# A change to a kernel

A Trainium2 kernel in raw Bass. Each change is traced through the code before it is run; then its result is given, and at the end why.

## The inputs

From the reference program:

~~~python
kernel_name = 'mk_decoder_postln_d1_seqx_r8_835e7f'
~~~

The reference program's inputs, by name, type and shape:

~~~text
x: float32 [8, 256, 128]
ctx_1024: float32 [8, 256, 128]
mask_BxS2_bf1: bool [8, 256]
L0_attn_w_in: float32 [384, 128]
L0_attn_w_out: float32 [128, 128]
L0_attn_beta: float32 [16, 11]
L0_xattn_Wq: float32 [128, 128]
L0_xattn_bq: float32 [128]
L0_xattn_Wk: float32 [128, 128]
L0_xattn_bk: float32 [128]
L0_xattn_Wv: float32 [128, 128]
L0_xattn_bv: float32 [128]
L0_xattn_Wp: float32 [128, 128]
L0_xattn_bp: float32 [128]
L0_ffn_Wr: float32 [128, 8]
L0_ffn_W1: float32 [8, 128, 512]
L0_ffn_W3: float32 [8, 128, 512]
L0_ffn_W2: float32 [8, 512, 128]
~~~

## The kernel

This version passes the check below. Parts that the changes do not touch are left out, as marked.

~~~python
from contextlib import ExitStack
import numpy as np
import concourse.bass as bass
from concourse import mybir
ALU = mybir.AluOpType
ACT = mybir.ActivationFunctionType
AX = mybir.AxisListType
F32 = mybir.dt.float32
BF16 = mybir.dt.bfloat16
U32 = mybir.dt.uint32
U8 = mybir.dt.uint8
P = 128
NB, S, D = 8, 256, 128
T = NB * S
NT = S // P
H, DH = 16, 8
M = 11
SC = float(np.float32(DH ** -0.5))
E, K, F = 8, 2, 512
CAP = 640
CT = CAP // P
FT = F // P
HALF = CAP // 2
ROW = D + 2
NROWS = E * CAP
EPS = 1e-5
CLAMP = 10000.0
FAR = 1.0e6
NOWHERE = 1 << 20
MASKED = 1.0e30
NSLOT = 8
QK_BUFS = 3
X_BUFS = 4
R2 = float(np.sqrt(2.0))
Q_PART = (0, 0, 0, 1, 1, 2)
K_PART = (0, 1, 2, 0, 1, 0)
MASK_ROW = 6 * DH
MAX_ROW = MASK_ROW + 1
C_ID, C_COS, C_SIN, C_TRI, C_BLK, C_SGN, C_IOTA, C_SGNC = 0, 128, 384, 640, 768, 800, 928, 960
NCONST = 961
W_Q, W_KV, W_O, W_XQ, W_XQR, W_XK, W_XKR, W_XV, W_XP = (128 * i for i in (0, 1, 3, 4, 5, 6, 7, 8, 9))
NWA = 128 * 11
# ... lines 43 to 59 left out
def build(nc, x_d, ctx_d, mrow_d, mcol_d, beta_d, wa_d, bias_d, brow_d, wr_d, w1_d, w3_d, w2_d, const_d, dest_d,
          rows_d, out_d):
    ctx = ExitStack()
    with ctx:
        def sb(name, shape, dt=F32):
            return ctx.enter_context(nc.sbuf_tensor(name, shape, dt))
        def sem(name):
            return ctx.enter_context(nc.semaphore(name))
        def dram(name, shape, dt=F32):
            return nc.dram_tensor(name, shape, dt, kind="Internal").ap()
# ... lines 70 to 72 left out
        banks = [ctx.enter_context(nc.psum_tensor(f"bank{i}", [P, 512], F32)) for i in range(2)]
        pairs = [ctx.enter_context(nc.psum_tensor(f"pair{i}", [P, 1024], F32)) for i in range(3)]
        BK = [banks[0][:, :], banks[1][:, :]] + [pairs[i // 2][:, 512 * (i % 2):512 * (i % 2) + 512] for i in range(6)]
# ... lines 76 to 145 left out
        ohsum = sb("ohsum", [P, E], BF16)
        dv = sb("dv", [P, NT])
        ev = sb("ev", [P, NT])
        ev1 = sb("ev1", [P, NT])
        pm = sb("pm", [P, NT * K, E])
        pos = sb("pos", [P, NT * K])
        over = sb("over", [P, NT * K])
        slf = sb("slf", [P, NT * K])
        slot = [sb(f"slot{i}", [P, NT * K], U32) for i in range(2)]
        xp = [sb(f"xp{i}", [P, NT, K, ROW]) for i in range(2)]
        def carve(tile, at, n):
            return tile[:, :, :, :].rearrange("p a b c -> p (a b c)")[:, at:at + n]
        xe = [carve(feat[i], 0, CT * ROW).rearrange("p (c r) -> p c r", c=CT) for i in range(2)]
        xeT = [carve(feat[i], 700, CAP) for i in range(2)]
        hid = [carve(feat[i], 1400, FT * CAP).rearrange("p (f c) -> p f c", f=FT) for i in range(2)]
        ye = [carve(feat[i], 4000, CT * D).rearrange("p (c d) -> p c d", c=CT) for i in range(2)]
        sil = [carve(feat[i], 4700, HALF) for i in range(2)]
        w2 = [carve(feat[i], 5100, F).rearrange("p (f d) -> p f d", f=FT) for i in range(2)]
        w1 = [wbd[i][:, 0:4, :].rearrange("p m n -> p (m n)") for i in range(2)]
        w3 = [wbd[i][:, 4:8, :].rearrange("p m n -> p (m n)") for i in range(2)]
        def spare(tile, at):
            f32 = tile[:, :, :].rearrange("p h s -> p (h s)").bitcast(F32)
            return f32[:, at * 4 * D:(at + 1) * 4 * D].rearrange("p (t d) -> p t d", d=D)
        yl = [[spare(qb[0], 2 * i + k) for k in range(K)] for i in range(2)]
        fin = [spare(qb[1], i) for i in range(2)]
        st6d = sb("st6d", [P, 16, 6])
        mvd = sb("mvd", [P, 16, 2])
        ved = sb("ved", [P, 16])
        rstdd = sb("rstdd", [P, 16])
        names = {}
        def s_(name):
            if name not in names:
                names[name] = sem(name)
            return names[name]
        par = lambda b: b % 2
        A_STEPS = range(-2, NB + 1)
        block = ctx.enter_context(nc.Block())
        @block.sync
        def _(sp):
            def load_x(b):
                if b >= X_BUFS:
                    sp.wait_ge(s_("x1_sum"), b - X_BUFS + 1)
                sp.dma_start(xin[b % X_BUFS][:, :, :], x_d[b * S:(b + 1) * S, :].rearrange("(t p) d -> p t d", p=P)) \
                    .then_inc(s_(f"x_in{b % X_BUFS}"), 16)
            def load_c(b):
                if b >= 2:
                    sp.wait_ge(s_("cT_mm"), b - 1)
                sp.dma_start(cin[par(b)][:, :, :], ctx_d[b * S:(b + 1) * S, :].rearrange("(t p) d -> p t d", p=P)) \
                    .then_inc(s_(f"c_in{par(b)}"), 16)
            def store_parts(b):
                sp.wait_ge(s_("rope_hi"), b + 1)
                sp.wait_ge(s_("rope_mid"), b + 1)
                sp.wait_ge(s_("rope_lo"), b + 1)
                sp.dma_start(parts_d[:, b], parts[par(b)][:, :, :, :]).then_inc(s_(f"parts_out{par(b)}"), 16)
            load_x(0)
            sp.dma_start(cn[:, :], const_d).then_inc(s_("const_in"), 16)
            sp.dma_start(wa[:, :], wa_d).then_inc(s_("wa_in"), 16)
            load_x(1)
            for tile, src in ((bias, bias_d), (brow, brow_d), (betas, beta_d), (mrow8, mrow_d), (mcol8, mcol_d),
                              (wr, wr_d)):
                sp.dma_start(tile[:, :], src).then_inc(s_("small_in"), 16)
            sp.dma_start(dest[:, :, :, :].rearrange("p b t k -> p (b t k)"), dest_d).then_inc(s_("small_in"), 16)
            load_x(2)
            load_x(3)
            load_c(0)
            load_c(1)
            sp.wait_ge(s_("zrow_set"), 2)
            for i in range(NROWS // (P * 4)):
                sp.dma_start(xe_d[i * 4 * P:(i + 1) * 4 * P, :].rearrange("(p r) n -> p (r n)", p=P), zrow[:, :]) \
                    .then_inc(s_("xe_cleared"), 16)
            for i in range(K * T // (P * 4)):
                sp.dma_start(yb_d[i * 4 * P:(i + 1) * 4 * P, :].rearrange("(p r) n -> p r n", p=P),
                             zrow[:, :].rearrange("p (r n) -> p r n", r=4)[:, :, 0:D]).then_inc(s_("y_cleared"), 16)
            sp.wait_ge(s_("qk_cleared"), 2 * QK_BUFS)
            for i in range(QK_BUFS):
                sp.dma_start(qb[i][MASK_ROW:MASK_ROW + 1, :, :].rearrange("p h s -> p (h s)"), rows_d[0:1, :]) \
                    .then_inc(s_("qk_rows"), 16)
                sp.dma_start(kb[i][MAX_ROW:MAX_ROW + 3, :, :].rearrange("p h s -> p (h s)"), rows_d[0:3, :]) \
                    .then_inc(s_("qk_rows"), 16)
            for i in A_STEPS:
                if 0 <= i - 1 < NB:
                    store_parts(i - 1)
                if 4 <= i + 4 < NB:
                    load_x(i + 4)
                if 2 <= i + 1 < NB:
                    load_c(i + 1)
            def pack(b):
                qd, kd = qb[b % QK_BUFS], kb[b % QK_BUFS]
                if b == 0:
                    sp.wait_ge(s_("qk_rows"), 32 * QK_BUFS)
                    sp.wait_ge(s_("maskb_set"), 1)
                if b >= QK_BUFS:
                    sp.wait_ge(s_("e_mm"), NSLOT * (b - QK_BUFS + 1))
                sp.wait_ge(s_(f"parts_out{par(b)}"), 16 * (b // 2 + 1))
                for r in range(6):
                    for which, part, dst in ((0, Q_PART[r], qd), (1, K_PART[r], kd)):
                        src = parts_d[:, b, part, which, :].rearrange("(h d) s -> d h s", d=DH)
                        sp.dma_start(dst[DH * r:DH * r + DH, :, :], src).then_inc(s_(f"packed{b % QK_BUFS}"), 16)
                sp.dma_start(qd[MAX_ROW:MAX_ROW + 3, :, :].rearrange("p h s -> p (h s)"), rows_d[3:6, :]) \
                    .then_inc(s_(f"packed{b % QK_BUFS}"), 16)
                sp.dma_start(kd[MASK_ROW:MASK_ROW + 1, :, :], maskb[b:b + 1, None, :].to_broadcast([1, H, S])) \
                    .then_inc(s_(f"packed{b % QK_BUFS}"), 16)
            def put_max(b):
                sp.wait_ge(s_("mT_ev"), b + 1)
                sp.wait_ge(s_("m_mm"), NSLOT * (b + 1))
                for r in range(3):
                    sp.dma_start(qb[b % QK_BUFS][MAX_ROW + r:MAX_ROW + r + 1, :, :], mT[par(b)][H * r:H * r + H, :]) \
                        .then_inc(s_(f"max_put{b % QK_BUFS}"), 16)
            for b in range(QK_BUFS):
                pack(b)
            for b in range(NB):
                put_max(b)
                if b + QK_BUFS < NB:
                    pack(b + QK_BUFS)
            def load_w(e):
                if e >= 2:
                    sp.wait_ge(s_("ye_mm"), CT * (e - 1))
                sm = s_(f"w_in{par(e)}")
                sp.dma_start(w1[par(e)], w1_d[e]).then_inc(sm, 16)
                sp.dma_start(w3[par(e)], w3_d[e]).then_inc(sm, 16)
                sp.dma_start(w2[par(e)][:, :, :], w2_d[e].rearrange("(f p) d -> p f d", p=P)).then_inc(sm, 16)
            def load_xe(e):
                if e >= 2:
                    sp.wait_ge(s_(f"ye_out{par(e)}"), 16 * CT * (e // 2))
                sp.dma_start(xe[par(e)], xe_d[e * CAP:(e + 1) * CAP, :].rearrange("(c p) r -> p c r", p=P)) \
                    .then_inc(s_(f"xe_in{par(e)}"), 16)
# ... lines 272 to 279 left out
                load_xe(e)
            sp.wait_ge(s_("ye_out0"), 8 * CT * E)
            sp.wait_ge(s_("ye_out1"), 8 * CT * E)
            def load_y(c):
                for k in range(K):
                    r = k * T + c * 4 * P
                    sp.dma_start(yl[par(c)][k][:, :, :], yb_d[r:r + 4 * P, :].rearrange("(t p) d -> p t d", p=P)) \
                        .then_inc(s_(f"y_in{par(c)}"), 16)
            load_y(0)
            load_y(1)
            for c in range(4):
                if c + 2 < 4:
                    sp.wait_ge(s_("y_sum"), c + 1)
                    load_y(c + 2)
            for c in range(4):
                sp.wait_ge(s_("fin_done"), 4 * (c + 1))
                sp.dma_start(out_d[c * 4 * P:(c + 1) * 4 * P, :].rearrange("(t p) d -> p t d", p=P), fin[par(c)][:, :, :]) \
                    .then_inc(s_(f"out_done{par(c)}"), 16)
            sp.wait_ge(s_("out_done0"), 32)
            sp.wait_ge(s_("out_done1"), 32)
            sp.wait_ge(s_("xe_cleared"), 16 * (NROWS // (4 * P)))
            sp.wait_ge(s_("y_cleared"), 16 * (K * T // (4 * P)))
        @block.tensor
        def _(pe):
            b_T, b_Q, b_KV, b_V2, b_ST, b_O, b_R1, b_R2 = BK
            def mm(out, lhsT, rhs, start=True, stop=True):
                return pe.matmul(out, lhsT, rhs, start=start, stop=stop)
            def transposes(i):
                if 0 <= i + 2 < NB:
                    b = i + 2
                    pe.wait_ge(s_(f"x_in{b % X_BUFS}"), 16 * (b // X_BUFS + 1))
                    if b == 0:
                        pe.wait_ge(s_("const_in"), 16)
                    else:
                        pe.wait_ge(s_("xT_ev"), b)
                    if b >= 4:
                        pe.wait_ge(s_("cT_ev"), b - 3)
                    for t in range(NT):
                        ins = pe.transpose(b_T[:, t * P:(t + 1) * P], xin[b % X_BUFS][:, t, :], ident)
                    ins.then_inc(s_("xT_mm"), 1)
                if 0 <= i - 1 < NB:
                    b = i - 1
                    pe.wait_ge(s_(f"c_in{par(b)}"), 16 * (b // 2 + 1))
                    pe.wait_ge(s_("xT_ev"), min(NB, b + 4))
                    if b >= 1:
                        pe.wait_ge(s_("cT_ev"), b)
                    for t in range(NT):
                        ins = pe.transpose(b_T[:, 256 + t * P:256 + (t + 1) * P], cin[par(b)][:, t, :], ident)
                    ins.then_inc(s_("cT_mm"), 1)
                    pe.wait_ge(s_("x1_done"), NT * (b + 1))
                    pe.wait_ge(s_("y_clip"), 2 * min(NB, b + 3))
                    for t in range(NT):
                        ins = pe.transpose(b_Q[:, t * P:(t + 1) * P], xres[:, b, t, :], ident)
                    ins.then_inc(s_("x1T_mm"), 1)
            def out_features(b, ms):
                if ms[0] == 0:
                    pe.wait_ge(s_("wbd_set"), 4 * (b + 1))
                    pe.wait_ge(s_("f_dve"), 4 * (b + 1))
                    pe.wait_ge(s_("f_pool"), 2 * (b + 1))
                    pe.wait_ge(s_("f8"), b + 1)
                    if b >= 1:
                        pe.wait_ge(s_("oT_ev"), b)
                for m in ms:
                    ins = mm(b_O[:, 0:S], wbd[par(b)][:, m, :], feat[par(b)][:, m, 0, :], m == 0, m == M - 1)
                if ms[-1] == M - 1:
                    ins.then_inc(s_("out_mm"), 1)
            def key_value(b):
                pe.wait_ge(s_("f_dve"), 4 * (b + 1))
                pe.wait_ge(s_("f_pool"), 2 * (b + 1))
                pe.wait_ge(s_("f8"), b + 1)
                pe.wait_ge(s_("val_ev"), b + 1)
                if b >= 1:
                    pe.wait_ge(s_("kvt_ev"), b)
                for t in range(NT):
                    for g in range(4):
                        ins = mm(b_ST[32 * g:32 * g + 32, 0:32 * M].rearrange("p (j v) -> p j v", j=M),
                                 val[par(b)][:, t, 32 * g:32 * g + 32],
                                 feat[par(b)][:, :, 1, t * P + 32 * g:t * P + 32 * g + 32], t == 0, t == NT - 1)
                ins.then_inc(s_("kv_mm"), 1)
            def project(b):
                pe.wait_ge(s_("xT_ev"), b + 1)
                if b == 0:
                    pe.wait_ge(s_("wa_in"), 16)
                if b >= 3:
                    pe.wait_ge(s_("x1T_ev"), b - 2)
                if b >= 1:
                    pe.wait_ge(s_("y_clip"), 2 * b)
                    pe.wait_ge(s_("val_ev"), b)
                mm(b_Q[:, 0:S], wa[:, W_Q:W_Q + D], xT[:, :])
                for t in range(NT):
                    ins = mm(b_KV[:, t * 256:(t + 1) * 256], xT[:, t * P:(t + 1) * P], wa[:, W_KV:W_KV + 2 * D])
                ins.then_inc(s_("qkv_mm"), 1)
            def rope_project(b):
                pe.wait_ge(s_("cT_ev"), b + 1)
                pe.wait_ge(s_("x1_sum"), b + 1)
                if b == 0:
                    pe.wait_ge(s_("rot_signs"), 2)
                for t in range(NT):
                    ins = mm(b_V2[:, t * P:(t + 1) * P], cT[:, t * P:(t + 1) * P], wa[:, W_XV:W_XV + D])
                ins.then_inc(s_("v2_mm"), 1)
                if b >= 1:
                    pe.wait_ge(s_("rope_mul"), 4 * b)
                mm(b_R1[:, S:2 * S], wa[:, W_XK:W_XK + D], cT[:, :])
                mm(b_R2[:, S:2 * S], wa[:, W_XKR:W_XKR + D], cT[:, :])
                pe.wait_ge(s_("x1T_ev"), b + 1)
                mm(b_R1[:, 0:S], wa[:, W_XQ:W_XQ + D], x1T[:, :])
                mm(b_R2[:, 0:S], wa[:, W_XQR:W_XQR + D], x1T[:, :]).then_inc(s_("rope_mm"), 1)
            def out_project(b):
                pe.wait_ge(s_("oT_ev"), b + 1)
                if b >= 1:
                    pe.wait_ge(s_("v2_ev"), b)
                for t in range(NT):
                    ins = mm(b_V2[:, t * P:(t + 1) * P], oT[:, t * P:(t + 1) * P], wa[:, W_O:W_O + D])
                ins.then_inc(s_("y_mm"), 1)
            for i in A_STEPS:
                transposes(i)
                if 0 <= i < NB:
                    out_features(i, list(range(0, 5)))
                if 0 <= i + 1 < NB:
                    key_value(i + 1)
                if 0 <= i < NB:
                    out_features(i, list(range(5, M)))
                if 0 <= i + 2 < NB:
                    project(i + 2)
                if 0 <= i - 1 < NB:
                    rope_project(i - 1)
                if 0 <= i < NB:
                    out_project(i)
            od, gb = BK[0], BK[1]
            m_pair, e_pair = pairs[0:2], pairs[2]
            def m_slot(n):
                b, k = divmod(n, NSLOT)
                c, hq = divmod(k, 4)
                if n == 0:
                    pe.wait_ge(s_("rope_mul"), 4 * NB)
                    pe.wait_ge(s_("v2_ev"), NB)
                    pe.wait_ge(s_("x1_sum"), NB)
                if k == 0:
                    pe.wait_ge(s_(f"packed{b % QK_BUFS}"), 16 * 14 * (b // QK_BUFS + 1))
                if n >= 2:
                    pe.wait_ge(s_("max_done"), n - 1)
                for g in range(4):
                    h = 4 * hq + g
                    ins = mm(m_pair[n % 2][:, g * S:(g + 1) * S], qb[b % QK_BUFS][:, h, c * P:(c + 1) * P],
                             kb[b % QK_BUFS][:, h, :])
                ins.then_inc(s_("m_mm"), 1)
            def max_transpose(b):
                pe.wait_ge(s_("nm_done"), b + 1)
                g_free(("mt", b))
                for c in range(NT):
                    ins = pe.transpose(gb[0:3 * H, :].bitcast(BF16)[:, c * P:(c + 1) * P],
                                       nm[:, c, :, :].rearrange("p r h -> p (r h)"), idb[:, :])
                ins.then_inc(s_("mT_mm"), 1)
            def e_slot(n):
                b, k = divmod(n, NSLOT)
                hq, kc = divmod(k, 2)
                if k == 0:
                    pe.wait_ge(s_(f"max_put{b % QK_BUFS}"), 48 * (b // QK_BUFS + 1))
                if n >= 1:
                    pe.wait_ge(s_("exp_done"), n)
                for g in range(4):
                    h = 4 * hq + g
                    ins = mm(e_pair[:, g * S:(g + 1) * S], kb[b % QK_BUFS][:, h, kc * P:(kc + 1) * P],
                             qb[b % QK_BUFS][:, h, :])
                ins.then_inc(s_("e_mm"), 1)
# ... lines 445 to 460 left out
            def g_free(use):
                if last[0] is not None:
                    name, c = last[0]
                    pe.wait_ge(s_(readers[name][0]), readers[name][1] * (c + 1))
                last[0] = use
            def wp(b):
                pe.wait_ge(s_("odn_done"), b + 1)
                g_free(("wp", b))
                for t in range(NT):
                    for tt in range(2):
                        ins = mm(gb[:, t * P:(t + 1) * P], odn[:, tt * S + t * P:tt * S + (t + 1) * P],
                                 wa[:, W_XP + tt * D:W_XP + (tt + 1) * D], tt == 0, tt == 1)
                ins.then_inc(s_("wp_mm"), 1)
            def x2_transpose(b):
                pe.wait_ge(s_("x2_done"), NT * (b + 1))
                g_free(("x2t", b))
                for t in range(NT):
                    ins = pe.transpose(gb[:, t * P:(t + 1) * P], x2[:, b, t, :], ident)
                ins.then_inc(s_("x2T_mm"), 1)
            def logits(b):
                pe.wait_ge(s_("x2T_ev"), b + 1)
                g_free(("log", b))
                for t in range(NT):
                    ins = mm(gb[:, t * E:(t + 1) * E], x2T[:, t * P:(t + 1) * P], wr[:, :])
                ins.then_inc(s_("lg_mm"), 1)
# ... lines 486 to 516 left out
            def xe_transpose(e):
                pe.wait_ge(s_(f"xe_in{par(e)}"), 16 * (e // 2 + 1))
                if e == 0:
                    pe.wait_ge(s_("pm_done"), NB)
                else:
                    pe.wait_ge(s_("xeT_ev"), 2 * e)
                for c in range(CT):
                    ins = pe.transpose(BK[c // 4][:, (c % 4) * P:(c % 4 + 1) * P], xe[par(e)][:, c, 0:D], ident)
                    if c >= 3:
                        ins.then_inc(s_("xeT_mm"), 1)
# ... lines 527 to 529 left out
                        n = (e * FT + f) * 2 + half
                        if f == 0 and half == 0:
                            pe.wait_ge(s_(f"w_in{par(e)}"), 48 * (e // 2 + 1))
                            pe.wait_ge(s_("xeT_ev"), 2 * (e + 1))
                        if n >= 2:
                            pe.wait_ge(s_("hid_done"), n - 1)
                        gu = pairs[n % 2]
                        r = xeT[par(e)][:, half * HALF:(half + 1) * HALF]
                        mm(gu[:, 0:HALF], w1[par(e)][:, f * P:(f + 1) * P], r)
                        mm(gu[:, 512:512 + HALF], w3[par(e)][:, f * P:(f + 1) * P], r).then_inc(s_("gu_mm"), 1)
            def down(e):
                pe.wait_ge(s_("hid_done"), 2 * FT * (e + 1))
                for c in range(CT):
                    if c % 4 == 0 and e >= 1:
                        pe.wait_ge(s_("ye_ev"), CT * e - (1 if c == 0 else 0))
                    o = pairs[2][:, c * P:(c + 1) * P]
                    for f in range(FT):
                        ins = mm(o, hid[par(e)][:, f, c * P:(c + 1) * P], w2[par(e)][:, f, :], f == 0, f == FT - 1)
                    ins.then_inc(s_("ye_mm"), 1)
            xe_transpose(0)
            for e in range(E):
                hidden(e)
                if e + 1 < E:
                    xe_transpose(e + 1)
                down(e)
        @block.scalar
        def _(act):
            b_T, b_Q, b_KV, b_V2, b_ST, b_O, b_R1, b_R2 = BK
            for i in A_STEPS:
                if 0 <= i + 2 < NB:
                    b = i + 2
                    act.wait_ge(s_("xT_mm"), b + 1)
                    if b >= 1:
                        act.wait_ge(s_("qkv_mm"), b)
                    act.copy(xT[:, :], b_T[:, 0:S]).then_inc(s_("xT_ev"), 1)
                if 0 <= i - 1 < NB:
                    b = i - 1
                    act.wait_ge(s_("cT_mm"), b + 1)
                    if b >= 1:
                        act.wait_ge(s_("rope_mm"), b)
                    act.copy(cT[:, :], b_T[:, S:2 * S]).then_inc(s_("cT_ev"), 1)
                    act.wait_ge(s_("x1T_mm"), b + 1)
                    act.copy(x1T[:, :], b_Q[:, 0:S]).then_inc(s_("x1T_ev"), 1)
                if 0 <= i < NB:
                    act.wait_ge(s_("out_mm"), i + 1)
                    if i >= 1:
                        act.wait_ge(s_("y_mm"), i)
                    act.copy(oT[:, :], b_O[:, 0:S]).then_inc(s_("oT_ev"), 1)
                if 0 <= i + 2 < NB:
                    b = i + 2
                    act.wait_ge(s_("qkv_mm"), b + 1)
                    act.wait_ge(s_("y_clip"), 2 * (b + 1))
                    act.copy(val[par(b)][:, :, :],
                             b_KV.rearrange("p (t k n) -> p t k n", t=NT, k=2)[:, :, 1, :]).then_inc(s_("val_ev"), 1)
                    fq = feat[par(b)]
                    act.activation(sq[:, 0, :], fq[:, 1].rearrange("p a s -> p (a s)"), ACT.Square, scale=0.5) \
                        .then_inc(s_("sq2"), 1)
                if 0 <= i - 1 < NB:
                    b = i - 1
                    act.wait_ge(s_("rope_sum"), b + 1)
                    if b >= 2:
                        act.wait_ge(s_(f"parts_out{par(b)}"), 16 * (b // 2))
                    act.copy(parts[par(b)][:, 0], rsum[:, :, :]).then_inc(s_("rope_hi"), 1)
                if 0 <= i + 2 < NB:
                    b = i + 2
                    fq = feat[par(b)]
                    act.wait_ge(s_("t2"), b + 1)
                    act.activation(sq[:, 1, :], fq[:, 2].rearrange("p a s -> p (a s)"), ACT.Square, scale=R2) \
                        .then_inc(s_("sq4"), 1)
                    act.wait_ge(s_("t4"), b + 1)
                    act.activation(fq[:, 8].rearrange("p a s -> p (a s)"), fq[:, 4].rearrange("p a s -> p (a s)"),
                                   ACT.Square, scale=R2).then_inc(s_("f8"), 1)
                if 0 <= i - 1 < NB:
                    b = i - 1
                    act.wait_ge(s_("rope_r"), b + 1)
                    act.copy(parts[par(b)][:, 1], rr[:, :, :]).then_inc(s_("rope_mid"), 1)
                if 0 <= i + 1 < NB:
                    b = i + 1
                    act.wait_ge(s_("w_done"), b + 1)
                    for g in range(4):
                        act.copy(wbd[par(b)][32 * g:32 * g + 32, :, 32 * g:32 * g + 32], wq_[32 * g:32 * g + 32, :, :]) \
                            .then_inc(s_("wbd_set"), 1)
            gb = BK[1]
            for n in range(NSLOT * (NB + 3)):
                b, k = divmod(n, NSLOT)
                if k == 1 and 0 <= b - 1 < NB:
                    c = b - 1
                    act.wait_ge(s_("mT_mm"), c + 1)
                    if c >= QK_BUFS:
                        act.wait_ge(s_(f"max_put{c % QK_BUFS}"), 48 * (c // QK_BUFS))
                    if c >= 2:
                        act.wait_ge(s_(f"max_put{(c - 2) % QK_BUFS}"), 48 * ((c - 2) // QK_BUFS + 1))
                    act.copy(mT[par(c)][:, :], gb[0:3 * H, :].bitcast(BF16)[:, 0:S]).then_inc(s_("mT_ev"), 1)
                m = n - 12
                if 0 <= m < NSLOT * NB:
                    act.wait_ge(s_("e_mm"), m + 1)
                    if m >= 2:
                        act.wait_ge(s_("pv_mm"), m - 1)
                    act.activation(pr[m % 2][:, :, :].rearrange("p g s -> p (g s)"), pairs[2][:, :], ACT.Exp, scale=SC) \
                        .then_inc(s_("exp_done"), 1)
                if k == 2 and 0 <= b - 3 < NB:
                    c = b - 3
                    act.wait_ge(s_("x2T_mm"), c + 1)
                    act.copy(x2T[:, :], gb[:, 0:S]).then_inc(s_("x2T_ev"), 1)
                if k == 5 and 0 <= b - 3 < NB:
                    c = b - 3
                    act.wait_ge(s_("dv_done"), c + 1)
                    act.activation(ev[:, :], dv[:, :], ACT.Exp).then_inc(s_("ev_done"), 1)
            for e in range(E):
                def take_xeT(e):
                    act.wait_ge(s_("xeT_mm"), 2 * e + 1)
                    act.copy(xeT[par(e)][:, 0:4 * P], BK[0][:, :]).then_inc(s_("xeT_ev"), 1)
                    act.wait_ge(s_("xeT_mm"), 2 * e + 2)
                    act.copy(xeT[par(e)][:, 4 * P:CAP], BK[1][:, 0:P]).then_inc(s_("xeT_ev"), 1)
# ... lines 644 to 655 left out
        def _(dve):
# ... lines 657 to 659 left out
            def link(ins):
                chain[0] += 1
                ins.then_inc(s_("dve_chain"), 1)
                dve.wait_ge(s_("dve_chain"), chain[0])
            def keep(ins):
                chain[0] += 1
                ins.then_inc(s_("dve_chain"), 1)
                return chain[0]
            def need(at):
                dve.wait_ge(s_("dve_chain"), at)
# ... lines 670 to 694 left out
            def clip(b):
                dve.wait_ge(s_("qkv_mm"), b + 1)
                y = feat[par(b)]
                ts(y[:, 1, 0, :], b_Q[:, 0:S], 1.0 / SC, -1.0 / SC, ALU.min, ALU.max).then_inc(s_("y_clip"), 1)
                ts(y[:, 1, 1, :].rearrange("p (t n) -> p t n", t=NT),
                   b_KV.rearrange("p (t k n) -> p t k n", t=NT, k=2)[:, :, 0, :],
                   1.0 / SC, -1.0 / SC, ALU.min, ALU.max).then_inc(s_("y_clip"), 1)
            def fl(b, m):
                return feat[par(b)][:, m].rearrange("p a s -> p (a s)")
            def features_low(b):
                dve.wait_ge(s_("sq2"), b + 1)
                dve.wait_ge(s_("y_clip"), 2 * (b + 1))
                ts(fl(b, 2), sq[:, 0, :], -1.0, None, ALU.add).then_inc(s_("t2"), 1)
            def features_mid(b):
                dve.wait_ge(s_("t2"), b + 1)
                stt(fl(b, 3), fl(b, 1), 2 * SC, fl(b, 2), ALU.mult, ALU.mult).then_inc(s_("f_dve"), 1)
                dve.wait_ge(s_("sq4"), b + 1)
                ts(fl(b, 4), sq[:, 1, :], -1.0, None, ALU.add).then_inc(s_("t4"), 1)
                dve.wait_ge(s_("t4"), b + 1)
                stt(fl(b, 5), fl(b, 1), 2 * SC, fl(b, 4), ALU.mult, ALU.mult).then_inc(s_("f_dve"), 1)
                stt(fl(b, 7), fl(b, 3), 2.0, fl(b, 4), ALU.mult, ALU.mult).then_inc(s_("f_dve"), 1)
                dve.wait_ge(s_("f8"), b + 1)
                stt(fl(b, 9), fl(b, 1), 2 * SC, fl(b, 8), ALU.mult, ALU.mult).then_inc(s_("f_dve"), 1)
            def combine(b):
                dve.wait_ge(s_("kv_mm"), b + 1)
                dve.transpose(kvt[:, :, :].rearrange("p j v -> p (j v)"), b_ST[:, 0:32 * M]).then_inc(s_("kvt_ev"), 1)
                dve.wait_ge(s_("kvt_ev"), b + 1)
                k = lambda j: kvt[:, j, :]
                w = lambda j: wq_[:, j, :]
                a3 = keep(stt(k(3), k(1), -SC, k(3), ALU.mult, ALU.add))
                a7 = keep(tt(k(7), k(7), k(5), ALU.subtract))
                keep(tt(k(8), k(8), k(0), ALU.subtract))
                a6 = keep(stt(k(6), k(6), 2.0, k(2), ALU.mult, ALU.subtract))
                a9 = keep(stt(k(9), k(1), -2.0 * SC, k(9), ALU.mult, ALU.add))
                need(a7)
                keep(tt(k(5), k(5), k(3), ALU.subtract))
                a7 = keep(stt(k(7), k(1), -SC, k(7), ALU.mult, ALU.add))
                need(a6)
                a10 = keep(stt(k(10), k(10), 2.0, k(6), ALU.mult, ALU.subtract))
                need(a7)
                keep(tt(k(9), k(9), k(7), ALU.subtract))
                need(a10)
                link(stt(k(10), k(2), -2.0, k(10), ALU.mult, ALU.add))
                if b >= 1:
                    dve.wait_ge(s_("wbd_set"), 4 * b)
                link(tt(wq_[:, :, :], kvt[:, :, :], bm[:, :, :], ALU.mult))
                v, y, x = tmp32[:, 0, :], tmp32[:, 1, :], tmp32[:, 2, :]
                keep(tt(v, w(7), w(9), ALU.add))
                b3 = keep(tt(w(3), w(3), w(5), ALU.subtract))
                b7 = keep(tt(w(7), w(7), w(9), ALU.subtract))
                bx = keep(tt(x, w(6), w(10), ALU.add))
                need(b3)
                by = keep(tt(y, w(3), v, ALU.add))
                need(b7)
                keep(tt(w(5), w(5), w(7), ALU.subtract))
                need(bx)
                keep(stt(w(2), x, -0.5, w(2), ALU.mult, ALU.add))
                keep(tt(w(6), w(6), w(10), ALU.subtract))
                need(by)
                keep(stt(w(1), y, -SC, w(1), ALU.mult, ALU.add))
                keep(tt(w(0), w(0), w(8), ALU.subtract))
                need(chain[0])
                dve.tensor_copy(tmp32[:, 0, 0:1], w(0)[:, 0:1]).then_inc(s_("w_done"), 1)
            def rope(b):
                dve.wait_ge(s_("v2_mm"), b + 1)
                tt(v2[:, b].rearrange("p t n -> p (t n)").rearrange("p (t n) -> p t n", t=NT),
                   b_V2[:, 0:S].rearrange("p (t n) -> p t n", t=NT),
                   brow[:, None, 0:D].to_broadcast([P, NT, D]), ALU.add).then_inc(s_("v2_ev"), 1)
                dve.wait_ge(s_("rope_mm"), b + 1)
                for w in range(2):
                    for bank, table, off, dst in ((b_R1, C_COS, 0, rc), (b_R2, C_SIN, 2, rs)):
                        stt(dst[:, w, :], bank[:, w * S:(w + 1) * S], bias[:, off + w:off + w + 1],
                            cn[:, table:table + S], ALU.add, ALU.mult).then_inc(s_("rope_mul"), 1)
                dve.wait_ge(s_("rope_mul"), 4 * (b + 1))
                if b >= 1:
                    dve.wait_ge(s_("rope_r"), b)
                tt(rsum[:, :, :], rc[:, :, :], rs[:, :, :], ALU.add).then_inc(s_("rope_sum"), 1)
            def rope_low(b):
                dve.wait_ge(s_("rope_mid"), b + 1)
                tt(parts[par(b)][:, 2], rr[:, :, :], parts[par(b)][:, 1], ALU.subtract).then_inc(s_("rope_lo"), 1)
            def norm_stats(src, st, mvt, done):
                for t in range(NT):
                    at = keep(dve.bn_stats(st[:, t, :], src[:, t, :]))
                need(at)
                for t in range(NT):
                    dve.bn_aggr(mvt[:, t, :], st[:, t, :]).then_inc(s_(done), 1)
            def norm1(b):
                dve.wait_ge(s_("y_mm"), b + 1)
                tt(ypre[:, :, :], b_V2[:, 0:S].rearrange("p (t n) -> p t n", t=NT), xin[b % X_BUFS][:, :, :], ALU.add) \
                    .then_inc(s_("x1_sum"), 1)
                dve.wait_ge(s_("x1_sum"), b + 1)
                norm_stats(ypre, st6, mv, "mv1")
            def norm1_end(b):
                dve.wait_ge(s_("rstd1"), b + 1)
                for t in range(NT):
                    ts(xres[:, b, t, :], ypre[:, t, :], mv[:, t, 0:1], rstd[:, t:t + 1], ALU.subtract, ALU.mult) \
                        .then_inc(s_("x1_done"), 1)
            for i in A_STEPS:
                if 0 <= i + 1 < NB:
                    combine(i + 1)
                if 0 <= i + 2 < NB:
                    clip(i + 2)
                if 0 <= i - 1 < NB:
                    rope(i - 1)
                if 0 <= i + 2 < NB:
                    features_low(i + 2)
                    features_mid(i + 2)
                if 0 <= i < NB:
                    norm1(i)
                if 0 <= i - 1 < NB:
                    rope_low(i - 1)
                if 0 <= i < NB:
                    norm1_end(i)
            od, gb = BK[0], BK[1]
            def row_max(n):
                b, k = divmod(n, NSLOT)
                c, hq = divmod(k, 4)
                dve.wait_ge(s_("m_mm"), n + 1)
                dve.tensor_reduce(mx[par(b)][:, c, 4 * hq:4 * hq + 4],
                                  pairs[n % 2][:, :].rearrange("p (g s) -> p g s", g=4), AX.X, ALU.max) \
                    .then_inc(s_("max_done"), 1)
            def split_max(b):
                dve.wait_ge(s_("max_done"), NSLOT * (b + 1))
                if b >= 1:
                    dve.wait_ge(s_("mT_mm"), b)
                m = mx[par(b)][:, :, :]
                link(ts(nm[:, :, 0, :], m, -1.0, None, ALU.mult))
                link(stt(mr[:, :, :], m, -1.0, nm[:, :, 0, :], ALU.mult, ALU.subtract))
                link(dve.tensor_copy(nm[:, :, 1, :], mr[:, :, :]))
                tt(nm[:, :, 2, :], mr[:, :, :], nm[:, :, 1, :], ALU.subtract).then_inc(s_("nm_done"), 1)
            def normalise(b):
                dve.wait_ge(s_("pv_mm"), NSLOT * (b + 1))
                dve.transpose(ot[:, :, :].rearrange("p a c -> p (a c)"), od).then_inc(s_("od_read"), 1)
                dve.wait_ge(s_("od_read"), b + 1)
                link(dve.reciprocal(rden[:, :, :], ot[:, :, 16:18]))
                link(tt(on[:, :, 0:16].rearrange("p a (j d) -> p a j d", j=2),
                        ot[:, :, 0:16].rearrange("p a (j d) -> p a j d", j=2),
                        rden[:, :, :, None].to_broadcast([P, 16, 2, DH]), ALU.mult))
                if b >= 1:
                    dve.wait_ge(s_("wp_mm"), b)
                dve.transpose(odn[:, :], on[:, :, :].rearrange("p a c -> p (a c)")).then_inc(s_("odn_done"), 1)
            def norm2(b):
                dve.wait_ge(s_("wp_mm"), b + 1)
                tt(u1[:, :, :], gb[:, 0:S].rearrange("p (t n) -> p t n", t=NT),
                   brow[:, None, D:2 * D].to_broadcast([P, NT, D]), ALU.add).then_inc(s_("u1_done"), 1)
                dve.wait_ge(s_("u1_done"), b + 1)
                for t in range(NT):
                    at = keep(stt(x2p[:, t, :], u1[:, t, :], tmask[:, b * NT + t:b * NT + t + 1], xres[:, b, t, :],
                                  ALU.mult, ALU.add))
                need(at)
                norm_stats(x2p, st6b, mvb, "mv2")
            def norm2_end(b):
                dve.wait_ge(s_("rstd2"), b + 1)
                for t in range(NT):
                    ts(x2[:, b, t, :], x2p[:, t, :], mvb[:, t, 0:1], rstdb[:, t:t + 1], ALU.subtract, ALU.mult) \
                        .then_inc(s_("x2_done"), 1)
            def route(b):
                dve.wait_ge(s_("lg_mm"), b + 1)
                ts(lg[:, :, :], gb[:, 0:NT * E].rearrange("p (t e) -> p t e", t=NT), CLAMP, -CLAMP, ALU.min, ALU.max) \
                    .then_inc(s_("lg_done"), 1)
                dve.wait_ge(s_("lg_done"), b + 1)
# ... lines 856 to 907 left out
            def hid_mul(n):
                e, r = divmod(n, 2 * FT)
                f, half = divmod(r, 2)
                dve.wait_ge(s_("silu_done"), n + 1)
                if r == 0 and e >= 2:
                    dve.wait_ge(s_("ye_mm"), CT * (e - 1))
                tt(hid[par(e)][:, f, half * HALF:(half + 1) * HALF], sil[n % 2], pairs[n % 2][:, 512:512 + HALF],
                   ALU.mult).then_inc(s_("hid_done"), 1)
            def take_y(e):
                for c in range(CT):
                    dve.wait_ge(s_("ye_mm"), CT * e + (4 if c < 4 else CT))
                    if c == 0 and e >= 2:
                        dve.wait_ge(s_(f"ye_out{par(e)}"), 16 * CT * (e // 2))
                    ts(ye[par(e)][:, c, :], pairs[2][:, c * P:(c + 1) * P], xe[par(e)][:, c, D:D + 1], None, ALU.mult) \
                        .then_inc(s_("ye_ev"), 1)
# ... lines 923 to 946 left out
        def _(pool):
            tt, ts = pool.tensor_tensor, pool.tensor_scalar
            def copy(out, src):
                return ts(out, src, 1.0, 0.0, ALU.mult, ALU.add)
            pool.memset(zrow[:, :], 0.0).then_inc(s_("zrow_set"), 1)
            pool.wait_ge(s_("zrow_set"), 1)
            pool.memset(zrow[:, :].rearrange("p (r n) -> p r n", r=4)[:, :, D + 1].bitcast(U32), NOWHERE) \
                .then_inc(s_("zrow_set"), 1)
            pool.memset(halfs[:, :], -0.5).then_inc(s_("halfs_set"), 1)
            for i in range(QK_BUFS):
                for tile in (qb[i], kb[i]):
                    pool.memset(tile[:, :, :].rearrange("p h s -> p (h s)").bitcast(U32), 0) \
                        .then_inc(s_("qk_cleared"), 1)
            for i in range(2):
                pool.memset(vp[i][:, :, :, :], 0.0).then_inc(s_("vp_const"), 1)
            pool.wait_ge(s_("vp_const"), 2)
            for i in range(2):
                for j in range(2):
                    pool.memset(vp[i][:, :, :, :].rearrange("p c (u j g) n -> p (c u) j g n", u=2, j=2)
                                [:, :, j, :, 16 + j:17 + j], 1.0).then_inc(s_("vp_const"), 1)
            pool.wait_ge(s_("halfs_set"), 1)
            def rsqrt(b, count, dst_v, mvt, dst, sem_mv, name, at, n):
                pool.wait_ge(s_(sem_mv), count)
                ts(dst_v, mvt, EPS, None, ALU.add).then_inc(s_("var_eps"), 1)
                at[0] += 1
                pool.wait_ge(s_("var_eps"), at[0])
                tt(dst, dst_v, halfs[:, 0:n], ALU.pow).then_inc(s_(name), 1)
            at = [0]
            def fl(b, m):
                return feat[par(b)][:, m].rearrange("p a s -> p (a s)")
            for i in A_STEPS:
                if 0 <= i + 2 < NB:
                    b = i + 2
                    pool.wait_ge(s_("t4"), b + 1)
                    tt(fl(b, 6), fl(b, 2), fl(b, 4), ALU.mult).then_inc(s_("f_pool"), 1)
                if 0 <= i - 1 < NB:
                    b = i - 1
                    pool.wait_ge(s_("rope_hi"), b + 1)
                    if b >= 1:
                        pool.wait_ge(s_("rope_lo"), b)
                    tt(rr[:, :, :], rsum[:, :, :], parts[par(b)][:, 0], ALU.subtract).then_inc(s_("rope_r"), 1)
                if 0 <= i + 2 < NB:
                    b = i + 2
                    pool.wait_ge(s_("f8"), b + 1)
                    tt(fl(b, 10), fl(b, 2), fl(b, 8), ALU.mult).then_inc(s_("f_pool"), 1)
                if 0 <= i < NB:
                    rsqrt(i, NT * (i + 1), ve[:, :], mv[:, :, 1], rstd[:, :], "mv1", "rstd1", at, NT)
            pool.wait_ge(s_("xe_cleared"), 16 * (NROWS // (4 * P)))
            for n in range(NSLOT * (NB + 3)):
                b, k = divmod(n, NSLOT)
                if k == 0 and 0 <= b < NB:
                    pool.wait_ge(s_("v2_ev"), b + 1)
                    if b == 0:
                        pool.wait_ge(s_("vp_const"), 6)
                    if b >= 2:
                        pool.wait_ge(s_("pv_mm"), NSLOT * (b - 1))
                    src = v2[:, b].rearrange("p c (u j g d) -> p (c u) j g d", u=2, j=2, g=4)
                    dst = vp[par(b)][:, :, :, :].rearrange("p c (u j g) n -> p (c u) j g n", u=2, j=2)
                    for j in range(2):
                        copy(dst[:, :, j, :, DH * j:DH * j + DH], src[:, :, j]).then_inc(s_("vp_set"), 1)
                if k == 7 and 0 <= b - 2 < NB:
                    c = b - 2
                    rsqrt(c, NT * (c + 1), veb[:, :], mvb[:, :, 1], rstdb[:, :], "mv2", "rstd2", at, NT)
                if k == 1 and 0 <= b - 3 < NB:
                    c = b - 3
                    pool.wait_ge(s_("x2_done"), NT * (c + 1))
                    if c >= 2:
                        pool.wait_ge(s_(f"rows_out{par(c)}"), 16 * NT * K * (c // 2))
                    for k_ in range(K):
                        copy(xp[par(c)][:, :, k_, 0:D], x2[:, c]).then_inc(s_("xp_set"), 1)
                    pool.tensor_copy(xp[par(c)][:, :, :, D + 1].bitcast(U32), dest[:, c]).then_inc(s_("xp_set"), 1)
                if k == 4 and 0 <= b - 3 < NB:
# ... lines 1019 to 1049 left out
def kernel(**inputs):
# ... lines 1051 to 1078 left out
    args = [nc.dram_tensor(k, v.shape, _mybir.dt.from_np(v.dtype), kind="ExternalInput").ap() for k, v in arrays.items()]
    out = nc.dram_tensor("out", (T, D), F32, kind="ExternalOutput").ap()
# ... lines 1081 to 1084 left out
~~~

## The check

Each version is built for the chip and then run in the instruction-level simulator with its race detector on. The run must end, and the outputs must be finite and agree with the reference within bounds. A version can fail by a data race, a semaphore race, a deadlock, NaN or inf, wrong values, a read of memory that it has not written, or a refusal by the build. The simulator fills memory that was never written with NaN and refuses most reads of bytes that still belong to an earlier tile.

## Change 1, to the kernel above

~~~diff
--- before.py
+++ after.py
@@ -178,7 +178,8 @@
                 names[name] = sem(name)
             return names[name]
         par = lambda b: b % 2
-        A_STEPS = range(-2, NB + 1)
+        LAG = 2
+        A_STEPS = range(-2, NB + LAG)
         block = ctx.enter_context(nc.Block())
         @block.sync
         def _(sp):
@@ -223,12 +224,12 @@
                 sp.dma_start(kb[i][MAX_ROW:MAX_ROW + 3, :, :].rearrange("p h s -> p (h s)"), rows_d[0:3, :]) \
                     .then_inc(s_("qk_rows"), 16)
             for i in A_STEPS:
-                if 0 <= i - 1 < NB:
-                    store_parts(i - 1)
+                if 0 <= i - LAG < NB:
+                    store_parts(i - LAG)
                 if 4 <= i + 4 < NB:
                     load_x(i + 4)
-                if 2 <= i + 1 < NB:
-                    load_c(i + 1)
+                if 2 <= i - LAG + 2 < NB:
+                    load_c(i - LAG + 2)
             def pack(b):
                 qd, kd = qb[b % QK_BUFS], kb[b % QK_BUFS]
                 if b == 0:
@@ -312,22 +313,22 @@
                         pe.wait_ge(s_("const_in"), 16)
                     else:
                         pe.wait_ge(s_("xT_ev"), b)
-                    if b >= 4:
-                        pe.wait_ge(s_("cT_ev"), b - 3)
+                    if b >= 3 + LAG:
+                        pe.wait_ge(s_("cT_ev"), b - 2 - LAG)
                     for t in range(NT):
                         ins = pe.transpose(b_T[:, t * P:(t + 1) * P], xin[b % X_BUFS][:, t, :], ident)
                     ins.then_inc(s_("xT_mm"), 1)
-                if 0 <= i - 1 < NB:
-                    b = i - 1
+                if 0 <= i - LAG < NB:
+                    b = i - LAG
                     pe.wait_ge(s_(f"c_in{par(b)}"), 16 * (b // 2 + 1))
-                    pe.wait_ge(s_("xT_ev"), min(NB, b + 4))
+                    pe.wait_ge(s_("xT_ev"), min(NB, b + LAG + 3))
                     if b >= 1:
                         pe.wait_ge(s_("cT_ev"), b)
                     for t in range(NT):
                         ins = pe.transpose(b_T[:, 256 + t * P:256 + (t + 1) * P], cin[par(b)][:, t, :], ident)
                     ins.then_inc(s_("cT_mm"), 1)
                     pe.wait_ge(s_("x1_done"), NT * (b + 1))
-                    pe.wait_ge(s_("y_clip"), 2 * min(NB, b + 3))
+                    pe.wait_ge(s_("y_clip"), 2 * min(NB, b + LAG + 2))
                     for t in range(NT):
                         ins = pe.transpose(b_Q[:, t * P:(t + 1) * P], xres[:, b, t, :], ident)
                     ins.then_inc(s_("x1T_mm"), 1)
@@ -360,8 +361,8 @@
                 pe.wait_ge(s_("xT_ev"), b + 1)
                 if b == 0:
                     pe.wait_ge(s_("wa_in"), 16)
-                if b >= 3:
-                    pe.wait_ge(s_("x1T_ev"), b - 2)
+                if b >= 2 + LAG:
+                    pe.wait_ge(s_("x1T_ev"), b - 1 - LAG)
                 if b >= 1:
                     pe.wait_ge(s_("y_clip"), 2 * b)
                     pe.wait_ge(s_("val_ev"), b)
@@ -371,7 +372,7 @@
                 ins.then_inc(s_("qkv_mm"), 1)
             def rope_project(b):
                 pe.wait_ge(s_("cT_ev"), b + 1)
-                pe.wait_ge(s_("x1_sum"), b + 1)
+                pe.wait_ge(s_("x1_sum"), min(NB, b + LAG))
                 if b == 0:
                     pe.wait_ge(s_("rot_signs"), 2)
                 for t in range(NT):
@@ -387,7 +388,9 @@
             def out_project(b):
                 pe.wait_ge(s_("oT_ev"), b + 1)
                 if b >= 1:
-                    pe.wait_ge(s_("v2_ev"), b)
+                    pe.wait_ge(s_("x1_sum"), b)
+                if b >= LAG:
+                    pe.wait_ge(s_("v2_ev"), b - LAG + 1)
                 for t in range(NT):
                     ins = mm(b_V2[:, t * P:(t + 1) * P], oT[:, t * P:(t + 1) * P], wa[:, W_O:W_O + D])
                 ins.then_inc(s_("y_mm"), 1)
@@ -401,8 +404,8 @@
                     out_features(i, list(range(5, M)))
                 if 0 <= i + 2 < NB:
                     project(i + 2)
-                if 0 <= i - 1 < NB:
-                    rope_project(i - 1)
+                if 0 <= i - LAG < NB:
+                    rope_project(i - LAG)
                 if 0 <= i < NB:
                     out_project(i)
             od, gb = BK[0], BK[1]
@@ -562,8 +565,8 @@
                     if b >= 1:
                         act.wait_ge(s_("qkv_mm"), b)
                     act.copy(xT[:, :], b_T[:, 0:S]).then_inc(s_("xT_ev"), 1)
-                if 0 <= i - 1 < NB:
-                    b = i - 1
+                if 0 <= i - LAG < NB:
+                    b = i - LAG
                     act.wait_ge(s_("cT_mm"), b + 1)
                     if b >= 1:
                         act.wait_ge(s_("rope_mm"), b)
@@ -584,8 +587,8 @@
                     fq = feat[par(b)]
                     act.activation(sq[:, 0, :], fq[:, 1].rearrange("p a s -> p (a s)"), ACT.Square, scale=0.5) \
                         .then_inc(s_("sq2"), 1)
-                if 0 <= i - 1 < NB:
-                    b = i - 1
+                if 0 <= i - LAG < NB:
+                    b = i - LAG
                     act.wait_ge(s_("rope_sum"), b + 1)
                     if b >= 2:
                         act.wait_ge(s_(f"parts_out{par(b)}"), 16 * (b // 2))
@@ -599,8 +602,8 @@
                     act.wait_ge(s_("t4"), b + 1)
                     act.activation(fq[:, 8].rearrange("p a s -> p (a s)"), fq[:, 4].rearrange("p a s -> p (a s)"),
                                    ACT.Square, scale=R2).then_inc(s_("f8"), 1)
-                if 0 <= i - 1 < NB:
-                    b = i - 1
+                if 0 <= i - LAG < NB:
+                    b = i - LAG
                     act.wait_ge(s_("rope_r"), b + 1)
                     act.copy(parts[par(b)][:, 1], rr[:, :, :]).then_inc(s_("rope_mid"), 1)
                 if 0 <= i + 1 < NB:
@@ -794,15 +797,15 @@
                     combine(i + 1)
                 if 0 <= i + 2 < NB:
                     clip(i + 2)
-                if 0 <= i - 1 < NB:
-                    rope(i - 1)
+                if 0 <= i - LAG < NB:
+                    rope(i - LAG)
                 if 0 <= i + 2 < NB:
                     features_low(i + 2)
                     features_mid(i + 2)
                 if 0 <= i < NB:
                     norm1(i)
-                if 0 <= i - 1 < NB:
-                    rope_low(i - 1)
+                if 0 <= i - LAG < NB:
+                    rope_low(i - LAG)
                 if 0 <= i < NB:
                     norm1_end(i)
             od, gb = BK[0], BK[1]
@@ -979,8 +982,8 @@
                     b = i + 2
                     pool.wait_ge(s_("t4"), b + 1)
                     tt(fl(b, 6), fl(b, 2), fl(b, 4), ALU.mult).then_inc(s_("f_pool"), 1)
-                if 0 <= i - 1 < NB:
-                    b = i - 1
+                if 0 <= i - LAG < NB:
+                    b = i - LAG
                     pool.wait_ge(s_("rope_hi"), b + 1)
                     if b >= 1:
                         pool.wait_ge(s_("rope_lo"), b)
~~~

### Trace

1. The diff, in order.
- `LAG = 2`; `A_STEPS` becomes `range(-2, 10)`, so i runs from -2 to 9.
- SP: `store_parts(i - 2)` and `load_c(i)` for i = 2..7; touches `parts`, `parts_d`, `cin`, `cT_mm`.
- PE `transposes`: the `cT_ev` wait for x (bank b_T), the batch of the c and x1 transposes, and the `xT_ev` and `y_clip` counts (b_T, b_Q).
- PE `project`: the `x1T_ev` wait (b_Q).
- PE `rope_project`: the `x1_sum` count (b_V2).
- PE `out_project`: `x1_sum` b plus `v2_ev` b-1 from b = 2 (b_V2).
- PE loop: `rope_project(i - 2)`.
- ACT: cT/x1T copies, `rope_hi` and `rope_mid` move to i-2.
- DVE: `rope` and `rope_low` move to i-2.
- Pool: `rope_r` moves to i-2.

2. Loop ends. Batch 7 of the rope stage needs i = 9, and `range(-2, 10)` holds it. All five engines loop over `A_STEPS`, and every printed `i - 1` guard is replaced, so each engine runs rope batches 0..7 at i = 2..9. `rope_mul` reaches 32 and `v2_ev` reaches 8, which `m_slot(0)` asks for.

3. Bank b_T, x half. At step i PE writes columns 0:256 for b = i+2. The last ACT read of the other half is the cT copy of step i-1, batch i-3 = b-5, so `cT_ev` must be b-4. The code says `if b >= 3 + LAG: pe.wait_ge(s_("cT_ev"), b - 2 - LAG)`. For b=5 (i=3) it waits for 1, batch 0, copied at step 2. For b=7 (i=5) it waits for 3, batch 2, step 4. For b=4 (i=2) no cT copy exists yet. The counts match the bank's users.

4. Bank b_T, c half. Batch b = i-2 writes 256:512 after x batch i+2 = b+4 in the same step, whose ACT copy brings `xT_ev` to b+5. The wait is `min(NB, b + LAG + 3)` = b+5. Trips: b=0 waits 5 (i=2, x batch 4); b=3 waits 8 (i=5, x batch 7); b=7 waits 8. Can it wait for a copy not yet reachable? ACT step i starts with that xT copy, needing `xT_mm` from this step and `qkv_mm` i+2 from the previous `project`; both are earlier on PE. `cT_ev >= b` covers the previous c copy.

5. Bank b_Q. The x1 transposes write 0:256. The last projection there is batch i+1 = b+3, read by `clip`, so `y_clip` must be 2(b+4); the wait is `2 * min(NB, b + LAG + 2)`. b=0 waits 8, clips 0..3, the last at i=1. b=4 waits 16, the last clip at i=5. In reverse, `project(b)` at i = b-2 follows x1 transposes of batch b-4, so `x1T_ev` must be b-3: the code has `b - 1 - LAG`, starting at b=4, waiting 1. Exact.

6. Steps 8 and 9 have no `project`. Does x1 transpose 7 overwrite b_Q while ACT still reads batch 6? `rope_project(6)` at step 8 waits `pe.wait_ge(s_("x1T_ev"), b + 1)` = 7 before PE reaches step 9. ACT's `x1T` write for batch 7 follows its wait on `rope_mm` 7. The question ends there.

7. Bank b_V2 has two kinds of writer. Order on PE: out(0), out(1), rope(0), out(2), rope(1), out(3), ..., rope(5), out(7), rope(6), rope(7).
- out(1): `x1_sum` 1, the reader of out(0).
- rope(0): `x1_sum` min(8,2)=2, the reader of out(1).
- out(2): `v2_ev` 2-2+1=1, the reader of rope(0).
- rope(3) at i=5: `x1_sum` 5, batch 4.
- out(5): `v2_ev` 4, batch 3.
- rope(6) at i=8: `x1_sum` 8.
- rope(7): `x1_sum` 8; what about batch 6's `v2` read? `rope_project(7)` writes b_V2 before its own `rope_mul` wait, and no `out_project` lies between rope(6) and rope(7), so no PE `v2_ev` wait for 7 is printed there.

8. That gap needs following. Between `v2_mm` 7 (step 8) and the V matmuls of batch 7, PE waits are `rope_mul` 24, `x1T_ev` 7, then step 9: `c_in1`, `xT_ev` 8, `cT_ev` 7, `x1_done` 16, `y_clip` 16, then `cT_ev` 8 and `x1_sum` 8, inside `rope_project(7)`. Which of these implies DVE's `v2_ev` for batch 6? `cT_ev` 8 is ACT's cT copy of batch 7 at step 9. ACT is strict FIFO, and in step 8 it ran `act.wait_ge(s_("rope_sum"), b + 1)` with b=6, i.e. 7. `rope_sum` 7 is incremented by DVE in `rope(6)` after the instruction that increments `v2_ev`.

9. Is the b_V2 read complete at that point, rather than merely issued? DVE issues the V add (`v2_ev`), then four `stt` (`rope_mul`), then the rsum add after `dve.wait_ge(s_("rope_mul"), 4 * (b + 1))`. The Trainium skill, in "PSUM — Partial Sum Buffer", calls the VectorE queue strict FIFO, and "VectorE: DVE Perf Modes" says the next DVE op does not start until the pipe empties. The V add is thus finished with its PSUM read before `rope_sum` 7. ACT passes `rope_sum` 7, runs `rope_hi`, then `rope_mid`, then the step 9 copy; PE sees `cT_ev` 8. The chain is v2 add → rope_sum 7 → ACT → cT_ev 8 → PE. It is indirect but present on every schedule, so the overwrite is ordered.

10. Banks b_R1 and b_R2: `pe.wait_ge(s_("rope_mul"), 4 * b)` precedes batch b's first matmul, independent of the lag. `cT` is rewritten only after `rope_mm` b.

11. SBUF lifetimes. `cin[par(b)]`: `load_c(b)` waits `cT_mm` b-1, so the transpose of b-2 has read it. At i=2, load_c(2) waits 1, given by PE step 2, and is needed at step 4. `xres[:, b]` and `v2[:, b]` are indexed by batch, so a later reader loses nothing. `rsum` is rewritten after `rope_r` b, whose Pool op follows `rope_hi`; `rr` after `rope_lo` b, which follows `rope_mid`. `parts[par(b)]` is rewritten after `parts_out` 16*(b//2); for b=2 that is 16, stored by SP at its step 2, against ACT step 4.

12. Cycles. SP step i waits for `rope_lo` i-1, then `load_x(i+4)` waits `x1_sum` i+1, from DVE step i; that x is used at PE step i+2. At i=3, `load_x(7)` follows store_parts(1) and is needed at step 5. In PE step i, `rope_project` needs `x1_sum` i, made in DVE step i-1 by norm1(i-1) from `y_mm` i of PE step i-1. DVE step i then needs `v2_mm` and `rope_mm` of PE step i before features and norm1. PE `out_project(i)` waits `v2_ev`, before features on DVE. ACT `rope_hi` waits `rope_sum`, earlier in DVE's step than `t2`, which ACT wants next; Pool's `t4`, `rope_hi`, `f8` order agrees. Steps 8 and 9 only drop work. No cycle appears.

13. Semaphore thresholds. Each `parts_out` and `c_in` parity has one DMA outstanding per consumed threshold, as store b+2 follows ACT's wait on store b, and load_c(b) follows `cT_mm` b-1. No wait can be met by a mixture.

14. Phase change. BK[0] and BK[1] were last read through `cT_ev` 8 and `x1T_ev` 8, both waited in rope_project(7); the pairs are covered by `rope_mul` 32, `v2_ev` 8 and `x1_sum` 8. The allocations of `rc`, `rs`, `rsum` and `rr` are in omitted lines, so possible aliasing there is not judged.

15. Weighing. Every recomputed count matches the new order of bank users. The riskiest access is the V matmul of `rope_project(7)` into b_V2 with no direct `v2_ev` wait, closed by `act.wait_ge(s_("rope_sum"), b + 1)` ahead of the batch 7 cT copy that `pe.wait_ge(s_("cT_ev"), b + 1)` awaits. The forecast is a pass.

Verdict before the run: it passes the check (chance of passing: 90 in 100).

### Result

The version passed the check.

## Why change 1 passed

A near version failed with a data race:

~~~text
PsumBankConflict: PSUM bank conflict (core 0): PE WRITE(pair0) and the earlier DVE READ(pair0) both use PSUM bank 3, partitions 0-31, and nothing orders them: the earlier instruction is DVE instruction #99 and engine PE is only synchronized with DVE instructions through #98.
Prior Instruction I-3383 : DVE TensorTensor wait:S[y_mm]>=1 out=[dt.float32@ypre_set:[[256, 128], [1, 256]]] in=[dt.float32@pair0_set+512:[[1024, 128], [1, 256]], dt.float32@xin0_set:[[256, 128], [1, 256]]] op=AluOpType.add  update:S[x1_sum]++1
[cut]
~~~

From that version to this one:

~~~diff
--- before.py
+++ after.py
@@ -388,4 +388,6 @@
             def out_project(b):
                 pe.wait_ge(s_("oT_ev"), b + 1)
+                if b >= 1:
+                    pe.wait_ge(s_("x1_sum"), b)
                 if b >= LAG:
                     pe.wait_ge(s_("v2_ev"), b - LAG + 1)
~~~

`b_V2` is `BK[3]`, the upper half of `pair0`. It receives the out-projection and the V matmuls.

Before the change, at i = 1, `rope_project(0)` ran first and its `x1_sum` wait of 1 protected `out_project(1)`. With `LAG = 2`, no rope batch stands between `out_project(0)` and `out_project(1)`. The second could overwrite the bank while `norm1(0)` reads it. The wait `pe.wait_ge(s_("x1_sum"), b)` with b = 1 closes this.

The near version lacks only that wait. Its message names bank 3 and the DVE read of `pair0_set+512` that waits `S[y_mm]>=1` and increments `x1_sum`: this is `norm1(0)`, DVE #99, while PE is ordered only through #98. The PE instruction is cut; it is likely the first matmul of `out_project(1)`.

From i = 2, `rope_project(i - LAG)` already waits `min(NB, b + LAG)` = i on `x1_sum`, so the new line binds only once. Rope readers are covered by `v2_ev` b - 1. The last rope pair is ordered through `rope_sum` 7 and `cT_ev` 8.

The deciding rule, that an engine needs a semaphore path to another engine's access of the same bank, comes from the message; the PSUM page says the same per bank and quadrant.

On a chip. No chip run of this version is shown, and a pass in the simulator leaves that open.

The trace in hindsight. The forecast was right. Step 7 decided it: it lists out(1) directly after out(0) and closes it with "`x1_sum` 1, the reader of out(0)", the access on which the near version fails. It did not say that this wait binds only there.

Step 9 overstates one rule: "the next DVE op does not start until the pipe empties". The same page adds that a next op that is not held starts earlier. The chain stands without it: VectorE is strict FIFO, and the rsum add waits `rope_mul` 28, whose increments come after the V add.

Step 14's pair list is incomplete: `b_O` is covered by `oT_ev` 8 in `out_project(7)`, and `b_KV` by `val_ev` 8. Its aliasing doubt rests on left-out lines; the pass settles it for the simulator only.

To carry over. When a stage that shares a PSUM bank is delayed in a software pipeline, list the bank's writers in their new order, first trips and drain included, and check that each writer waits for the previous writer's reader; a wait inside the moved stage may have protected its neighbour.
